# A change to a kernel

A Trainium2 kernel in Tile. Each change is traced through the code before it is run; then its result is given, and at the end why.

## The inputs

The reference program's inputs, by name, type and shape:

~~~text
x: float32 [6250, 128]
src: int32 [100000]
dst: int32 [100000]
edge_attr_16: float32 [100000, 16]
edge_type_8: int32 [100000]
edge_weight1: float32 [100000, 1]
L0_gnn_W_l: float32 [128, 128]
L0_gnn_b_l: float32 [128]
L0_gnn_W_r: float32 [128, 128]
L1_gnn_weight: float32 [8, 128, 128]
L1_gnn_bias: float32 [128]
L2_gnn_W: float32 [5, 256, 256]
L2_gnn_w_ih: float32 [768, 256]
L2_gnn_w_hh: float32 [768, 256]
L2_gnn_b_ih: float32 [768]
L2_gnn_b_hh: float32 [768]
L2_gnn_l0_w: float32 [256, 384]
L2_gnn_l0_b: float32 [256]
L2_gnn_l1_w: float32 [128, 256]
L2_gnn_l1_b: float32 [128]
L3_gnn_eW1: float32 [272, 128]
L3_gnn_eb1: float32 [128]
L3_gnn_eW2: float32 [128, 128]
L3_gnn_eb2: float32 [128]
L3_gnn_nW1: float32 [256, 128]
L3_gnn_nb1: float32 [128]
L3_gnn_nW2: float32 [128, 128]
L3_gnn_nb2: float32 [128]
~~~

## The kernel

This version passes the check below. Parts that the changes do not touch are left out, as marked.

~~~python
# ... lines 1 to 3 stand in the diff
from concourse import mybir
from concourse.masks import make_identity
from concourse._compat import with_exitstack
F32 = mybir.dt.float32
BF16 = mybir.dt.bfloat16
I32 = mybir.dt.int32
AF = mybir.ActivationFunctionType
ALU = mybir.AluOpType
AX = mybir.AxisListType
P = 128
N, E, D = 6250, 100000, 128
NT = (N + P - 1) // P
NPAD = NT * P
EP, EC = 125, E // 125
# ... lines 18 to 22 left out
LNB = 7
LAYERS = 5
# ... lines 25 to 30 left out
US = 128
AL = 8
SU = 22
DW = 512
SLOTS = 18
# ... lines 36 to 41 left out
NK = (E + P - 1) // P
NKP = 7 * P
WB = 56
SG = 7
# ... lines 46 to 54 left out
def place(tc, sort, rows, ps, ident, ones, key_i, keep, last_i, k):
# ... lines 56 to 58 left out
    before = sort.tile([P, P], F32, name=f"before{k}")
    nc.vector.tensor_scalar(before, jp, 0.0, None, op0=ALU.is_gt)
# ... lines 61 to 87 left out
    while s < EC:
        nxt = sort.tile([NT, EC], F32, tag="scan", bufs=2, name=f"scan{k}_{s}")
        nc.vector.tensor_copy(nxt[:, :s], cur[:, :s])
        nc.vector.tensor_add(nxt[:, s:], cur[:, s:], cur[:, :EC - s])
        cur, s = nxt, 2 * s
# ... lines 93 to 111 left out
    end = sort.tile([NT, 1], F32, tag="end", name=f"end{k}")
    nc.vector.tensor_add(end, base, num)
    diag = sort.tile([NT, NT], F32, tag="diag", name=f"diag{k}")
    nc.vector.tensor_scalar(diag, ident[:NT, :NT], end, None, op0=ALU.mult)
# ... lines 116 to 121 left out
    for b in range(NT):
        oh = one_of(b, f"oi{k}_{b}")
        part = pos if b == 0 else sort.tile([EP, EC], F32, tag="part", bufs=2, name=f"part{k}_{b}")
        for h in range(2):
# ... lines 126 to 130 left out
            nc.vector.tensor_mul(part[:, cs], p[:EP, :EH], oh[:, cs])
        if b:
            nc.vector.tensor_add(pos, pos, part)
# ... lines 134 to 139 left out
    row = rows.tile([EP, EC], I32, name=f"row{k}")
# ... lines 141 to 143 left out
def general(ctx: ExitStack, tc: tile.TileContext, a, out):
# ... lines 145 to 167 left out
    with tc.tile_pool(name="sort", bufs=1) as sort:
# ... lines 169 to 190 left out
        def scatter(rec, j, table, row, c, group):
            st = nc.gpsimd.indirect_dma_start(
                out=table, out_offset=bass.IndirectOffsetOnAxis(ap=row[:, c:c + 1], axis=0),
                in_=rec[:, j, :], in_offset=None)
            tc.declare_no_dep(st.ins, group=group, reason="rows of other edges")
            tc.add_to_no_dep_group(group, st.ins)
# ... lines 197 to 200 left out
        nc.vector.scalar_tensor_tensor(rec1[:, :, 2], typ_i, float(NPAD), src_i, op0=ALU.mult, op1=ALU.add)
        nc.vector.tensor_copy(rec1[:, :, 3], wgt)
        for c in range(EC):
            scatter(rec1, c, rec1_d, row1, c, "rec1")
        row2 = place(tc, sort, sort, ps, ident, ones, src_i, keep2, last2, 2)
        CB = 50
        attr = a["edge_attr_16"].rearrange("(p c) k -> p c k", p=EP)
        for c0 in range(0, EC, CB):
            at = sort.tile([EP, CB, 16], F32, tag="at", bufs=2, name=f"at{c0}")
            nc.sync.dma_start(at, attr[:, c0:c0 + CB, :])
            rec2 = sort.tile([EP, CB, R2], F32, tag="rec2", bufs=2, name=f"rec2_{c0}")
            nc.vector.tensor_copy(rec2[:, :, 3:], at)
# ... lines 213 to 217 left out
            for c in range(c0, c0 + CB):
                scatter(rec2, c - c0, rec2_d, row2, c, "rec2")
# ... lines 220 to 222 left out
    xT = node.tile([P, NPAD], F32, name="xT")
# ... lines 224 to 261 left out
    def edge_sums(table, width, idx, sums, name, weighted=False, count=None):
        acc = None
        for g in range(NG):
            p = ps(f"{name}_p{g}")
            full = width
            for j in range(G):
                w = g * G + j
                if count is None:
                    msg = work.tile([P, 256], F32, tag="msg", bufs=12, name=f"{name}_m{w}")
                else:
                    msg = count[w % len(count)]
# ... lines 273 to 307 left out
    with tc.tile_pool(name="l0", bufs=1) as l0:
        sums = dram.tile([NG * P, D + 1], F32, name="sums0")
        ring = []
        for i in range(12):
            t = l0.tile([P, D + 1], F32, name=f"ring{i}")
            nc.vector.memset(t[:, D:D + 1], 1.0)
            ring.append(t)
# ... lines 315 to 317 left out
        edge_sums(a["x"], D, src1, sums, "e0", count=ring)
# ... lines 319 to 354 left out
    with tc.tile_pool(name="l1", bufs=1) as l1:
# ... lines 356 to 383 left out
    with tc.tile_pool(name="l2", bufs=1) as l2:
# ... lines 385 to 402 left out
        for layer in range(LAYERS):
# ... lines 404 to 413 left out
            ks = [0] if layer == 0 else [0, 1]
# ... lines 415 to 418 left out
            for t0, t1 in chunks:
# ... lines 420 to 433 left out
                hold = [xT[:, cs]] if layer == 0 else [hT[:, 0, cs], hT[:, 1, cs]]
# ... lines 435 to 501 left out
    with tc.tile_pool(name="l3", bufs=1) as l3:
# ... lines 503 to 580 left out
        for t0 in range(0, NT, LNB):
            y = l3.tile([P, LNB, D], F32, tag="y", bufs=2, name=f"y{t0}")
            layer_norm(x[:, t0:t0 + LNB, :], t0, y)
            whole = min(LNB, NT - 1 - t0)
# ... lines 585 to 588 left out
def even(ctx: ExitStack, tc: tile.TileContext, a, out, rec_t, row_t, start_d, list_d, x_in, ends):
# ... lines 590 to 613 left out
    steps = [r for t in range(0, NT - 1, 6) for r in (range(t, t + 4), range(t + 4, t + 6))] + [range(NT - 1, NT)]
    dense, sparse = steps[0:16:2], steps[1::2] + steps[16:]
    chunk_of = {t: c for c, ts in enumerate(steps) for t in ts}
    adj_d = [dram.tile([P, NT * DW], BF16, name=f"adj_d{i}") for i in range(len(dense))]
    hT_d = [dram.tile([P, 2 * len(ts) * P], F32, name=f"hT_d{c}") for c, ts in enumerate(steps)]
    listed = [t for ts in sparse for t in ts]
    src_l = const.tile([P, len(listed), SLOTS], I32, name="src_l")
    loc_l = const.tile([P, len(listed), SLOTS], F32, name="loc_l")
    hots = [(i, j) for i in range(len(listed)) for j in range(SLOTS)]
# ... lines 623 to 634 left out
    def play(*events):
        for _, f in sorted((e for es in events for e in es), key=lambda e: e[0]):
            f()
# ... lines 638 to 678 left out
    with tc.tile_pool(name="f0", bufs=1) as l0, \
# ... lines 680 to 692 left out
        XG = 7
# ... lines 694 to 701 left out
        def list_load(i):
            t, n = sparse[i][0], len(sparse[i])
            dst_ls[i] = dst_l = l0.tile([P, 2, SLOTS], I32, tag="dst_l", bufs=3, name=f"dst_l{i}")
            _, at = nc.values_load_multi_w_load_instructions(
# ... lines 706 to 714 left out
        CN = 7
# ... lines 716 to 732 left out
        def counts(b, at, to):
            v = {}
            def row():
                p = ps(f"row_p{b}")
                nc.tensor.matmul(p[:, :CN], ident, zero_c, start=True, stop=False)
                for q in range(RQ):
                    ended = l0.tile([EP, CN * P], BF16, tag="ended", bufs=2, name=f"ended{b}_{q}")
# ... lines 740 to 756 left out
            def first():
# ... lines 758 to 761 left out
                v["T"] = fT = l0.tile([CN, P], F32, tag="firstT", bufs=3, name=f"firstT{b}")
# ... lines 763 to 769 left out
                nc.vector.tensor_sub(nT, nT, v.pop("T"))
# ... lines 771 to 776 left out
            ev = [(at, row)]
# ... lines 778 to 798 left out
                keys[d] = key = l0.tile([P, NSUB], F32, tag="key", bufs=2, name=f"key{d}")
# ... lines 800 to 824 left out
        def stored(d, g):
            ts = slice(XG * g, XG * (g + 1))
# ... lines 827 to 833 left out
        def dense0(d, s):
# ... lines 835 to 843 left out
            if s == NT - 1:
                aggT[dense[d]] = aT = l0.tile([P, DW], F32, tag="aT0", bufs=2, name=f"aT0_{d}")
# ... lines 846 to 859 left out
        def sparse0(k):
# ... lines 861 to 867 left out
            if j == SLOTS - 1:
                sums["t", listed[i]] = ag = l0.tile([P, D], F32, tag="ag0", bufs=3, name=f"ag0_{i}")
                nc.vector.tensor_reduce(ag, p[:, :3 * D].rearrange("p (q d) -> p d q", q=3), AX.X, ALU.add)
                del sums["s", i]
        def turned0(t):
            ts = steps[chunk_of[t]]
            if t == ts[0]:
                aggT[ts] = l0.tile([P, 2 * P], F32, tag="aT0s", bufs=2, name=f"aT0s_{t}")
            j = t - ts[0]
            p = ps(f"agT_p{t}")
            nc.tensor.transpose(p[:, :P], sums.pop(("t", t)), ident)
            nc.scalar.copy(aggT[ts][:, j * P:(j + 1) * P], p[:, :P])
        def post(ts, at, by):
            m, n, r0 = len(ts), len(ts) * P, ts[0] * P
            h = {}
            ev = []
            def rows(d, w=D):
                return d[r0:r0 + n, :].rearrange("(n p) d -> p n d", p=P)
            def load():
                h["xr"] = xr = l0.tile([P, 4, D], F32, tag="xr", bufs=3, name=f"xr{r0}")
                if ts[-1] == NT - 1:
                    nc.vector.memset(xr[:, m - 1, :], 0.0)
                    nc.sync.dma_start(xr[:last, m - 1, :], a["x"][(NT - 1) * P:N, :])
                else:
                    nc.sync.dma_start(xr[:, :m, :], rows(a["x"]))
            def turn(key, name):
                p = ps(f"{name}_p{r0}")
                for j in range(m):
                    nc.tensor.transpose(p[:, j * P:(j + 1) * P], h[key][:, j, :], ident)
                h[name] = xT = l0.tile([P, DW], F32, tag=name, bufs=2, name=f"{name}{r0}")
                nc.scalar.copy(xT[:, :n], p[:, :n])
            def out1():
                aT = aggT.pop(ts)
# ... lines 901 to 904 left out
                for j in range(m):
                    nc.vector.scalar_tensor_tensor(o[:, j, :], p[:, j * D:(j + 1) * D], rc[:, ts[j]:ts[j] + 1], b_l,
# ... lines 907 to 917 left out
            def norm():
                sq = h["x"]
                ss = l0.tile([P, 4], F32, tag="ss", bufs=2, name=f"fss{r0}")
                nc.vector.tensor_reduce(ss[:, :m], sq[:, :m, :], AX.X, ALU.add)
# ... lines 922 to 925 left out
            def normed():
# ... lines 927 to 934 left out
                nc.sync.dma_start(rows(x1_d), x[:, :m, :])
            def product(j, i):
# ... lines 937 to 940 left out
                t = ts[j]
                nc.sync.dma_start(hw_v[t * P:(t + 1) * P, 4 * i:4 * i + 4], ht.rearrange("p (r d) -> p r d", d=D))
            seq = [load, lambda: turn("xr", "xT0"), out1, out2, norm, normed, None, None, lambda: turn("x", "xT1"), None]
            for j in range(m):
                for i in range(2):
                    seq.append(lambda j=j, i=i: product(j, i))
            for k, f in enumerate(seq):
                if f:
                    ev.append((at + (by - at) * k / len(seq), f))
            return ev
        with tc.manual_schedule(engines=FOUR):
# ... lines 952 to 962 left out
            order = [(d, us) for d in range(len(dense))
# ... lines 964 to 967 left out
            events = []
            for g in range(3):
                events.append((0.8, lambda g=g: parts_load(0, g)))
            for d in range(len(dense)):
                mine = [us for e, us in order if e == d]
                for k, us in enumerate(mine):
                    t = d + (k + 0.5) / len(mine)
                    g = order.index((d, us)) + 2
                    nxt = [(order[g][0], u) for u in order[g][1]] if g < len(order) else []
                    if us[0] % SU == 6:
                        b = us[0] // SU * SU + SU
                        events.append((t - 1e-6, lambda d=d, b=b: block_hots(d, b) if b < NSUB else block_hots(d + 1, 0)))
                    events.append((t, lambda d=d, us=us, nxt=nxt: subtiles(d, us, nxt)))
                events.append((d + 0.3, lambda d=d: chunk_rows(d + 1)))
                events.append((d + 0.6, lambda d=d: chunk_keys(d + 1)))
                for g in range(NT // XG):
                    events.append((d + 1 + 0.13 * g, lambda d=d, g=g: stored(d, g)))
                for s in range(NT):
                    events.append((d + 1 + (s + 0.5) / NT, lambda d=d, s=s: dense0(d, s)))
                events += post(dense[d], d + 2.02, d + 2.95 if d < 7 else d + 2.5)
            for b in range(NT // CN):
                events += counts(b, 0.01 + 0.37 * b, 0.01 + 0.37 * min(b + 1, NT // CN - 1) + 0.66)
            for i in range(1, len(sparse)):
                t = 0.3 + 8.2 * 2 * SLOTS * i / len(hots)
                if i > 1:
                    events.append((t - 0.8, lambda i=i: list_load(i)))
                events.append((t - 0.45, lambda i=i: list_locs(i)))
            for k in range(len(hots)):
                t = 0.3 + 8.2 * (k + 0.5) / len(hots)
                events.append((t, lambda k=k: sparse0(k)))
                i, j = hots[k]
                if j == SLOTS - 1:
                    events.append((t + 0.05, lambda i=i: turned0(listed[i])))
                    ts = steps[chunk_of[listed[i]]]
                    if listed[i] == ts[-1]:
                        events += post(ts, t + 0.08, t + 1.0 if i < 13 else t + 0.6)
            for c in range(NC3):
                w0, w1 = (c * K3 + KFULL, (c + 1) * K3) if c < NC3 - 1 else (c * K3, W3)
                events.append((0.5 + c * 0.5, lambda w0=w0, w1=w1: nc.sync.dma_start(
                    rec3_v[:, w0:w1, :], fill3.to_broadcast([P, w1 - w0, R3]))))
            play(events)
    later = ctx.enter_context(tc.tile_pool(name="flater", bufs=1))
    with ExitStack() as ctx1:
        l1 = ctx1.enter_context(tc.tile_pool(name="f1", bufs=1))
# ... lines 1012 to 1020 left out
        whole = E // P
        q = whole // P
        def raw(name, dtype, pad, s):
# ... lines 1024 to 1026 left out
            nc.sync.dma_start(t[:whole - q * P, q, :], s[q * P * P:whole * P].rearrange("(k p) -> k p", p=P))
            nc.sync.dma_start(t[whole - q * P:NK - q * P, q, :E - whole * P],
                              s[whole * P:E].rearrange("(o p) -> o p", o=1))
            return t
        def turned(t, name, dtype, pool=l1):
            r = pool.tile([P, NKP], dtype, name=f"turned_{name}")
            for g in range(0, NKP // P, 4):
                m = min(4, NKP // P - g)
                p = ps(f"turn_{name}{g}")
                for j in range(m):
                    nc.tensor.transpose(p[:, j * P:(j + 1) * P], t[:, g + j, :], ident)
                nc.vector.tensor_copy(r[:, g * P:(g + m) * P], p[:, :m * P])
            return r
# ... lines 1040 to 1044 left out
        nc.vector.scalar_tensor_tensor(f_r, typ_r, float(NPAD), src_r, op0=ALU.mult, op1=ALU.add)
        hwi = turned(f_r, "hw", I32)
        d_r = lt.tile([P, NKP // P, P], F32, name="d_r")
        nc.vector.tensor_copy(d_r, dst_r)
        dst_t = turned(d_r, "dst", F32, lt)
        wgt = turned(wgt_r, "wgt", F32)
# ... lines 1051 to 1055 left out
        for k in range(NK):
            lo, hi = max(8 * k - WB, 0), min(8 * k - WB + P, NPAD)
            for c in range(lo // 512, (hi - 1) // 512 + 1):
                last_k[c] = k
        def layer1(c, p):
            t0, t1 = chunks[c]
            m, n = t1 - t0, (t1 - t0) * P
            rows = [d[t0 * P:t1 * P, :].rearrange("(n p) d -> p n d", p=P) for d in (x1_d, x2_d, tab[0])]
            x = l1.tile([P, 4, D], F32, tag="x1", bufs=2, name=f"x1_{c}")
            nc.sync.dma_start(x[:, :m, :], rows[0])
# ... lines 1066 to 1072 left out
            nc.sync.dma_start(rows[1], x[:, :m, :])
            s2 = l1.tile([P, 4, 2, D], F32R, tag="s2", bufs=2, name=f"s2_{c}")
            halve([s2[:, :m, q, :] for q in range(2)], x[:, :m, :])
            nc.sync.dma_start(rows[2], s2[:, :m].rearrange("p n q d -> p n (q d)").bitcast(F32))
# ... lines 1077 to 1084 left out
        def fused():
            for layer in range(LAYERS):
# ... lines 1087 to 1110 left out
        for t, v, rest in ((dst_i, a["dst"], 0), (src_i, a["src"], NPAD + P)):
# ... lines 1112 to 1133 left out
        CA = 32
        def products():
            for c in range(0, NK, 8):
                if c % CA == 0:
                    n = min(CA, NK - c)
                    raw_at = sort.tile([P, CA, 16], F32, tag="at", name=f"f_at{c}")
# ... lines 1140 to 1142 left out
                    at = sort.tile([P, CA, 4, 16], F32R, tag="at4", bufs=2, name=f"f_at4_{c}")
                    halve([at[:, :n, 0, :], at[:, :n, 2, :]], raw_at[:, :n, :])
                    for q in (1, 3):
                        nc.vector.tensor_copy(at[:, :n, q, :], at[:, :n, q - 1, :].bitcast(F32))
                m = min(8, NK - c)
                p = ps(f"at_p{c}")
                for j in range(0, m, 2):
                    o = c % CA + j
                    nc.tensor.transpose(p[:, j * 64:j * 64 + P], at[:, o:o + 2].rearrange("p c q k -> p (c q k)").bitcast(F32),
# ... lines 1152 to 1170 left out
        for k in range(NK):
# ... lines 1172 to 1182 left out
            lo, hi = max(w0, 0), min(w0 + P, NPAD)
            for c in range(lo // 512, (hi - 1) // 512 + 1):
# ... lines 1185 to 1191 left out
                if k == last_k[c]:
                    layer1(c, sums.pop(c))
        for _ in placed:
            pass
        for _ in made:
            pass
        for _ in fusing:
            pass
    with tc.tile_pool(name="f2", bufs=1) as l2, \
            tc.tile_pool(name="f2p", bufs=1, space=bass.MemoryType.PSUM) as psum:
        def ps(name, tag="g", bufs=4):
            return psum.tile([P, 512], F32, tag=tag, bufs=bufs, name=name)
        whh = load_w(l2, "w_hhT", 2, 6 * D)
        bih = load_c(l2, "b_ih", 6)
        bhh = load_c(l2, "b_hh", 6)
        brz = l2.tile([P, 4], F32, name="f_brz")
        nc.vector.tensor_add(brz, bih[:, :4], bhh[:, :4])
        hs = l2.tile([P, NT, 2, 2, D], F32R, name="hs")
        wfs, abs_, afs, sums, aggT, new, hold, msgs, hot, recs = ({} for _ in range(10))
        AHEAD = 6
        BETWEEN = 30
        apart_by = l2.tile([1, 1], F32, name="apart_by")
        CB = 2
        SG = 2
        NG2 = -(-NT // SG)
        def ab_load(layer, d, g):
            if g >= NG2:
                layer, d, g = (layer, d + 1, g - NG2) if d < 7 else (layer + 1, 0, g - NG2)
            if layer == LAYERS:
                return
            s0, s1 = g * SG, min(g * SG + SG, NT)
            abs_[layer, d, g] = ab = l2.tile([P, SG, DW], BF16, tag="ab", bufs=6, name=f"ab{layer}_{d}_{g}")
            nc.sync.dma_start(ab[:, :s1 - s0, :].rearrange("p s n -> p (s n)"), adj_d[d][:, s0 * DW:s1 * DW])
        def ab_cast(layer, d, g):
            if g >= NG2:
                layer, d, g = (layer, d + 1, g - NG2) if d < 7 else (layer + 1, 0, g - NG2)
            if layer == LAYERS:
                return
            m = min(SG, NT - g * SG)
            afs[layer, d, g] = af = l2.tile([P, SG, DW], F32R, tag="af", bufs=3, name=f"af{layer}_{d}_{g}")
            nc.scalar.copy(af[:, :m, :], abs_.pop((layer, d, g))[:, :m, :])
        def hs_load(layer, g):
            s0, s1 = 7 * g, 7 * g + 7
            rows = tab[table(layer)][s0 * P:s1 * P, :].rearrange("(n p) d -> p n d", p=P)
            if layer == 0:
                for q in range(2):
                    nc.sync.dma_start(hs[:, s0:s1, q, 0, :].bitcast(F32), rows[:, :, q * D:(q + 1) * D])
            else:
                nc.sync.dma_start(hs[:, s0:s1].rearrange("p n q k d -> p n (q k d)").bitcast(F32), rows)
        def table(layer):
            return 0 if layer == 0 else 1 + layer % 2
        def wf_load(layer):
            wfs[layer] = wf = l2.tile([P, 2, 6 * D], F32, tag="wf", bufs=2, name=f"f_wf{layer}")
            nc.sync.dma_start(wf.rearrange("p k n -> p (k n)"), wf_d[layer * P:(layer + 1) * P, :])
        def dense2(layer, d, s):
            ks = [0] if layer == 0 else [0, 1]
            if s == 0:
                for k in ks:
                    sums[layer, d, k] = ps(f"ag_p{layer}_{d}_{k}", "ag", 2)
            g = s // SG
            if s % SG == 0:
                ab_load(layer, d, g + 6)
                ab_cast(layer, d, g + 2)
            for k in ks:
                for q in range(2):
                    nc.tensor.matmul(sums[layer, d, k], hs[:, s, q, k, :], afs[layer, d, g][:, s % SG, :],
                                     start=(s == 0 and q == 0), stop=(s == NT - 1 and q == 1))
            if s % SG == SG - 1 or s == NT - 1:
                del afs[layer, d, g]
            if s == NT - 1:
                aggT[layer, 2 * d] = aT = l2.tile([P, 2, DW], F32, tag="aT", name=f"aT{layer}_{2 * d}")
                for k in ks:
                    nc.scalar.copy(aT[:, k, :], sums.pop((layer, d, k)))
        def fetch(layer, k):
            if k >= len(hots):
                return
            i, j = hots[k]
            w = 2 * D if layer == 0 else 4 * D
            msgs[layer, k] = msg = l2.tile([P, 4 * D], F32R, tag="msg", bufs=AHEAD + 1, name=f"m2_{layer}_{k}")
            gather(msg[:, :w].bitcast(F32), tab[table(layer)], src_l[:, i, j:j + 1])
        def hot2(layer, k):
            if k >= len(hots):
                return
            i, j = hots[k]
            hot[layer, k] = s = l2.tile([P, P], F32R, tag="S", bufs=8, name=f"s2_{layer}_{k}")
            nc.vector.tensor_scalar(s, iota_h, loc_l[:, i, j:j + 1], None, op0=ALU.is_equal)
        def sparse2(layer, k):
            w = D if layer == 0 else 2 * D
            i, j = hots[k]
            fetch(layer, k + AHEAD)
            hot2(layer, k + 6)
            if j == 0:
                sums[layer, "s", i] = ps(f"sp_p{layer}_{i}", "sp", 2)
            p = sums[layer, "s", i]
            nc.tensor.matmul(p[:, :2 * w], hot.pop((layer, k)), msgs.pop((layer, k))[:, :2 * w],
                             start=(j == 0), stop=(j == SLOTS - 1))
            if j == SLOTS - 1:
                sums[layer, "a", i] = ag = l2.tile([P, 2 * D], F32, tag="ag", bufs=2, name=f"ag2_{layer}_{i}")
                nc.vector.tensor_reduce(ag[:, :w], p[:, :2 * w].rearrange("p (q d) -> p d q", q=2), AX.X, ALU.add)
                del sums[layer, "s", i]
        def turned(layer, i):
            ks = [0] if layer == 0 else [0, 1]
            t = listed[i]
            c = chunk_of[t]
            if t == steps[c][0]:
                aggT[layer, c] = l2.tile([P, 2, 2 * P], F32, tag="aTs", bufs=2, name=f"aT{layer}_{c}")
            x = (t - steps[c][0]) * P
            ag = sums.pop((layer, "a", i))
            p = ps(f"agT_p{layer}_{i}")
            for k in ks:
                nc.tensor.transpose(p[:, k * P:(k + 1) * P], ag[:, k * D:(k + 1) * D], ident)
            nc.vector.tensor_copy(aggT[layer, c][:, :len(ks), x:x + P],
                                  p[:, :len(ks) * P].rearrange("p (k n) -> p k n", n=P))
        def hold_load(layer, c):
            n = len(steps[c]) * P
            hold[layer, c] = t = l2.tile([P, 2, DW if n == DW else 2 * P], F32, tag="hold" + ("" if n == DW else "s"),
                                         name=f"hold{layer}_{c}")
            if layer == 0:
# ... lines 1310 to 1316 stand in the diff
            v = {}
            def held():
                v["hold"] = hold.pop((layer, c))
                kind = "" if n == DW else "s"
                new[layer, c] = l2.tile([P, 2, DW if n == DW else 2 * P], F32, tag="new" + kind, name=f"new{nm}")
            def part(name, block, f, of, start, stop):
                ms = slice((2 * block + f) * P, (2 * block + f + 1) * P)
                if start:
                    v[name, f] = ps(f"{name}{nm}_{f}")
                p = v[name, f]
                for i, k in enumerate(ks):
                    if of == "hold":
                        w, src = whh, v["hold"][:, k, :n]
                    else:
                        w, src = wfs[layer], aggT[layer, c][:, k, :n]
                    nc.tensor.matmul(p[:, :n], w[:, k, ms], src, start=(start and i == 0),
                                     stop=(stop and i == len(ks) - 1))
            def r_in(f):
                part("r", 0, f, "agg", False, True)
                v["R", f] = r = l2.tile([P, DW], F32, tag="r", bufs=2, name=f"r_{nm}_{f}")
                nc.scalar.activation(r[:, :n], v.pop(("r", f))[:, :n], AF.Sigmoid, bias=brz[:, f:f + 1])
            def h_in(f):
                part("h", 2, f, "hold", True, True)
            def i_in(f):
                r = v["R", f]
                part("i", 2, f, "agg", True, True)
                nc.vector.scalar_tensor_tensor(r[:, :n], v.pop(("h", f))[:, :n], bhh[:, 4 + f:5 + f], r[:, :n],
                                               op0=ALU.add, op1=ALU.mult)
            def z_in(f):
                r = v["R", f]
                part("z", 1, f, "agg", False, True)
                nc.vector.tensor_add(r[:, :n], r[:, :n], v.pop(("i", f))[:, :n])
                v["Z", f] = z = l2.tile([P, DW], F32, tag="z", name=f"z_{nm}_{f}")
                nc.scalar.activation(z[:, :n], v.pop(("z", f))[:, :n], AF.Sigmoid, bias=brz[:, 2 + f:3 + f])
                v["N", f] = ng = l2.tile([P, DW], F32, tag="ng", name=f"ng_{nm}_{f}")
                nc.scalar.activation(ng[:, :n], r[:, :n], AF.Tanh, bias=bih[:, 4 + f:5 + f])
            def end(f):
                r, z, ng = v.pop(("R", f)), v.pop(("Z", f)), v.pop(("N", f))
                to = new[layer, c][:, f, :n]
                if f in ks:
                    nc.vector.tensor_sub(r[:, :n], v["hold"][:, f, :n], ng[:, :n])
                    nc.vector.tensor_mul(r[:, :n], r[:, :n], z[:, :n])
                    nc.vector.tensor_add(to, r[:, :n], ng[:, :n])
                else:
                    nc.vector.tensor_mul(r[:, :n], z[:, :n], ng[:, :n])
                    nc.vector.tensor_sub(to, ng[:, :n], r[:, :n])
# ... lines 1363 to 1376 stand in the diff
                v = {}
                def turn(g=g, v=v):
                    p = ps(f"hr_p{layer}_{c}_{g}")
                    for k in range(2):
                        nc.tensor.transpose(p[:, k * P:(k + 1) * P], new[layer, c][:, k, g * P:(g + 1) * P], ident)
                    v["r2"] = r2 = l2.tile([P, 2, 2 * D], F32R, tag="r2", bufs=4, name=f"r2_{layer}_{c}_{g}")
                    halve([r2[:, q, :] for q in range(2)], p[:, :2 * D])
                    if g + 1 == len(ts):
                        del new[layer, c]
# ... lines 1386 to 1393 stand in the diff
                return
            recs[b] = rec = l2.tile([P, CB, R3], F32, tag="rec3", bufs=4, name=f"f_rec3_{b}")
            nc.sync.dma_start(rec.rearrange("p c r -> p (c r)"), edge_d[:, b * CB * R3:(b + 1) * CB * R3])
        def scatter(c, apart=False):
            if apart:
                nc.gpsimd.memset(apart_by, 0.0)
            if c % CB == 0:
                rec_load(c // CB + 3)
            st = nc.gpsimd.indirect_dma_start(
                out=rec3_d, out_offset=bass.IndirectOffsetOnAxis(ap=row3[:, c:c + 1], axis=0),
# ... lines 1404 to 1464 stand in the diff
            tc.tile_pool(name="f2mp", bufs=1, space=bass.MemoryType.PSUM) as psum:
        w0 = load_w(l2, "l0_wT", 3, 256)
        b0 = load_c(l2, "l0_b", 2)
        w1 = load_w(l2, "l1_wT", 2, D)
        b1 = all_of(l2, "L2_gnn_l1_b", D)
        for c, ts in enumerate(steps):
            m, n, t0 = len(ts), len(ts) * P, ts[0]
            xT = l2.tile([P, 512], F32, tag="xT2", bufs=3, name=f"xT2_{c}")
# ... lines 1473 to 1493 left out
            layer_norm([h[:, t, :] for t in ts], [h[:, t, :] for t in ts], f"c{c}")
    with tc.tile_pool(name="f3", bufs=1) as l3, \
# ... lines 1496 to 1516 left out
        by_dst = dram.tile([NPAD, D], F32, name="by_dst")
        def turn(t0, t1, name):
# ... lines 1519 to 1524 left out
        for t0, t1 in chunks:
            m = t1 - t0
            xT = turn(t0, t1, "xT3a")
            pr = []
            for i in range(2):
# ... lines 1530 to 1533 left out
                pr.append(p.rearrange("p (t d) -> p t d", d=D)[:, :m, :])
# ... lines 1535 to 1543 left out
        def owners(c, s0, s1):
            n = chunks[c][1] - chunks[c][0]
            return [i for i in range(n)
                    if (i == 0 or s1 > 2048 * i - SPILL) and (i == n - 1 or s0 < 2048 * (i + 1) + SPILL)]
# ... lines 1548 to 1551 left out
        held = [{} for _ in groups]
        sums = {}
        def load(i):
# ... lines 1555 to 1558 left out
            held[i]["rg"] = rg
        def index(i):
            m = groups[i][2]
            rg = held[i]["rg"]
            ix = l3.tile([P, 4], I32, tag="ix", bufs=4, name=f"f_ix{i}")
            nc.vector.tensor_copy(ix[:, :m], rg[:, :m, D])
            kh = l3.tile([P, 4], FP16, tag="kh", bufs=6, name=f"kh{i}")
            nc.vector.tensor_copy(kh[:, :m], rg[:, :m, D + 1])
            held[i].update(ix=ix, kh=kh)
        def fetch(i):
            m = groups[i][2]
            ix = held[i].pop("ix")
            msg = l3.tile([P, 4, D], F32, tag="msg", bufs=8, name=f"f_m3_{i}")
            for j in range(m):
                gather(msg[:, j, :], by_dst, ix[:, j:j + 1])
            held[i]["msg"] = msg
        def add(i):
            m = groups[i][2]
            msg, rg = held[i]["msg"], held[i]["rg"]
            nc.vector.tensor_add(msg[:, :m, :], msg[:, :m, :], rg[:, :m, :D])
        def spread(i):
            m = groups[i][2]
            e = m * P
            msg, kh = held[i].pop("msg"), held[i].pop("kh")
# ... lines 1583 to 1593 left out
            held[i].update(keys=keys, dT=dT)
        def by_owner(i):
            c, g, m, _, _ = groups[i]
            e = m * P
            keys = held[i].pop("keys")
            ohs = []
            for q in owners(c, g * P, g * P + e):
                oh = l3.tile([P, 512], BF16, tag="oh3", bufs=4, name=f"oh3_{i}_{q}")
                nc.vector.tensor_scalar(oh[:, :e], keys[:, :e], own[:, q:q + 1], None, op0=ALU.is_equal)
                ohs.append((q, oh))
            held[i]["ohs"] = ohs
        def first(i):
# ... lines 1606 to 1608 left out
            ohs = held[i].pop("ohs")
# ... lines 1610 to 1613 left out
            held[i]["p_h"] = p_h
        def first_out(i):
            e = groups[i][2] * P
            dT = held[i].pop("dT")
            nc.vector.tensor_tensor(dT[:, :e], held[i].pop("p_h")[:, :e], dT[:, :e], op=ALU.add)
            hs = l3.tile([P, 512], F32, tag="hs", bufs=2, name=f"f_hs{i}")
            nc.scalar.activation(hs[:, :e], dT[:, :e], AF.Silu, bias=eb1)
            held[i]["hs"] = hs
        def second(i):
            e = groups[i][2] * P
            p_m = ps(f"m_p{i}", "m", 1)
            nc.tensor.matmul(p_m[:, :e], e2[:, 0, :], held[i].pop("hs")[:, :e], start=True, stop=True)
            mT = l3.tile([P, 512], F32, tag="mT", bufs=2, name=f"mT{i}")
            nc.scalar.activation(mT[:, :e], p_m[:, :e], AF.Silu, bias=eb2)
            held[i]["mT"] = mT
        def back(i):
            c, g, m, _, _ = groups[i]
            e = m * P
            mT = held[i].pop("mT")
# ... lines 1633 to 1637 left out
            held[i]["ms"] = ms
            hot = []
            for j in range(m):
# ... lines 1641 to 1644 left out
                nc.vector.tensor_scalar(s[:, :a1 - a0], iota_w[:, a0:a1], held[i]["rg"][:, j, D + 1:], None,
                                        op0=ALU.is_equal)
                hot.append((a0, a1, s))
            held[i]["hot"] = hot
            del held[i]["rg"]
        def gathered(i):
# ... lines 1651 to 1655 left out
            ms = held[i].pop("ms")
            for j, (a0, a1, s) in enumerate(held[i].pop("hot")):
                nc.tensor.matmul(sums[c][:, a0:a1], ms[:, j * P:(j + 1) * P], s[:, :a1 - a0],
                                 start=False, stop=(stop and j == m - 1))
            if stop:
                t0, t1 = chunks[c]
                aT = l3.tile([P, 512], F32, tag="aTn", bufs=2, name=f"f_aTn{c}")
                nc.vector.tensor_copy(aT[:, :(t1 - t0) * P], sums.pop(c)[:, :(t1 - t0) * P])
                ended.append((i, c, aT))
# ... lines 1665 to 1687 left out
        ended, node_work = [], []
        with tc.manual_schedule(engines=FOUR):
            last_i = len(groups) - 1
            def at(i, f):
                if 0 <= i <= last_i:
                    f(i)
            for i in range(9):
                at(i, load)
            for i in range(6):
                at(i, index)
            for i in range(5):
                at(i, fetch)
            for i in range(-3, last_i + 4):
                if i >= 0:
                    at(i + 9, load)
                    at(i + 6, index)
                    at(i + 5, fetch)
                at(i + 3, add)
                at(i + 1, by_owner)
                at(i + 2, spread)
                at(i, first)
                at(i, first_out)
                at(i - 1, second)
                at(i - 2, back)
                at(i - 3, gathered)
                while ended:
                    node_work.append(nodes(*ended.pop(0)[1:]))
                if node_work and next(node_work[0], "end") == "end":
                    node_work.pop(0)
# ... lines 1717 to 1719 left out
        for t0 in range(0, NT, LNB):
            y = l3.tile([P, LNB, D], F32, tag="y", bufs=2, name=f"f_y{t0}")
            layer_norm([h[:, t0 + j, :] for j in range(LNB)], [y[:, j, :] for j in range(LNB)], f"d{t0}")
            whole = min(LNB, NT - 1 - t0)
            nc.sync.dma_start(out[t0 * P:(t0 + whole) * P, :].rearrange("(n p) d -> p n d", p=P), y[:, :whole, :])
            if whole < LNB:
                nc.sync.dma_start(out[(NT - 1) * P:N, :], y[:last, LNB - 1, :])
def place_src(tc, sort, ps, ident, key_i, row):
# ... lines 1728 to 1730 left out
    before = sort.tile([P, P], F32, name="g_before")
    nc.vector.tensor_scalar(before, jp, 0.0, None, op0=ALU.is_gt)
# ... lines 1733 to 1759 left out
    while s < NK:
        nxt = sort.tile([NT, NK], F32, tag="scan", bufs=2, name=f"g_scan_{s}")
        nc.vector.tensor_copy(nxt[:, :s], cur[:, :s])
        nc.vector.tensor_add(nxt[:, s:], cur[:, s:], cur[:, :NK - s])
        cur, s = nxt, 2 * s
# ... lines 1765 to 1772 left out
    for b in range(NT):
        oh = one_of(b, f"g_oi{b}")
        part = pos if b == 0 else sort.tile([P, NK], F32, tag="part", bufs=2, name=f"g_part_{b}")
        for i in range(2):
# ... lines 1777 to 1781 left out
            nc.vector.tensor_mul(part[:, cs], p[:, :NK // 2], oh[:, cs])
        if b:
            nc.vector.tensor_add(pos, pos, part)
# ... lines 1785 to 1812 left out
def gnn_kernel(ctx: ExitStack, tc: tile.TileContext, a, out):
# ... lines 1814 to 1826 left out
    with tc.tile_pool(name="prep", bufs=1) as prep, \
# ... lines 1828 to 1846 left out
        NR = 10
# ... lines 1848 to 1863 left out
        for q in range(RQ):
            ended = prep.tile([EP, NR * P], BF16, name=f"ended{q}")
# ... lines 1866 to 1895 left out
        at = prep.tile([NR, P], F32, name="at")
        nc.vector.tensor_copy(at, p_t[:NR, :P])
        at_i = prep.tile([NR, P], I32, name="at_i")
        nc.vector.tensor_scalar(at_i, at, 0.0, float(E), op0=ALU.max, op1=ALU.min)
# ... lines 1900 to 1936 left out
        per = prep.tile([NT, 2], F32, name="per")
# ... lines 1938 to 1941 left out
        before = prep.tile([P, P], F32, name="p_before")
        nc.vector.tensor_scalar(before, jp, 0.0, None, op0=ALU.is_ge)
# ... lines 1944 to 1977 left out
        def table_row(d):
            o = 2 * from_t[d]
            part = rec_d[o:o + 2 * AL * (rows_t - 1) + 2 * US]
# ... lines 1981 to 2042 left out
~~~

## The check

Each version is built for the chip and then run in the instruction-level simulator with its race detector on. The run must end, and the outputs must be finite and agree with the reference within bounds. A version can fail by a data race, a semaphore race, a deadlock, NaN or inf, wrong values, a read of memory that it has not written, or a refusal by the build. The simulator fills memory that was never written with NaN and refuses most reads of bytes that still belong to an earlier tile. Tile gives a tile its slot at its first write; tiles of one tag take their slots in the order in which the code first writes them, while other ready work may be reordered; a deadlock over slots is found when the kernel is built. The race detector takes semaphore waits and drains, with what follows from them, as order. Queue order serves between TensorE's matmuls and transposes, except in the row-tile case below; on another engine it does not order a compute instruction's write after an earlier compute instruction's read, whatever the distance. It also counts as data races, when nothing orders them, two engines on one PSUM bank and 32-partition quadrant, reads included; two matmuls from different row tiles of one tiling mode into one bank and quadrant; and two Pool instructions in which different Q7 cores both read or both write the same 16 partitions, the cores being counted from each operand's start partition. A wait on an engine's compute instruction covers its earlier compute instructions. Most reads of SBUF or PSUM bytes last written under another tensor's name are refused, padding included.

## Change 1, to the kernel above

~~~diff
--- before.py
+++ after.py
@@ -1,3 +1,4 @@
+import heapq
 from contextlib import ExitStack
 import concourse.bass as bass
 import concourse.tile as tile
@@ -1310,7 +1311,7 @@
                 nc.sync.dma_start(t[:, 0, :n], xT_d[:, steps[c][0] * P:steps[c][0] * P + n])
             else:
                 nc.sync.dma_start(t[:, :, :n], hT_d[c].rearrange("p (k n) -> p k n", k=2))
-        def gates(layer, c, at, by):
+        def gates(layer, c):
             ks = [0] if layer == 0 else [0, 1]
             n = len(steps[c]) * P
             nm = f"{layer}_{c}"
@@ -1363,14 +1364,15 @@
             def done():
                 del aggT[layer, c]
                 nc.scalar.dma_start(hT_d[c].rearrange("p (k n) -> p k n", k=2), new[layer, c][:, :, :n])
-            seq = [held]
+            u = len(ks) * n * 4 / 2400
+            halves = []
             for f in range(2):
-                seq += [lambda f=f: part("r", 0, f, "hold", True, False), lambda f=f: r_in(f), lambda f=f: h_in(f),
-                        lambda f=f: i_in(f), lambda f=f: part("z", 1, f, "hold", True, False), lambda f=f: z_in(f),
-                        lambda f=f: end(f)]
-            seq += [None, done]
-            return [(at - 0.12, lambda: hold_load(layer, c))] + [(at + (by - at) * k / len(seq), f) for k, f in enumerate(seq) if f]
-        def rows(layer, c, at, by):
+                halves.append([(0, held)] if f == 0 else [])
+                halves[f] += [(u, lambda f=f: part("r", 0, f, "hold", True, False)), (u, lambda f=f: r_in(f)),
+                              (u, lambda f=f: h_in(f)), (u, lambda f=f: i_in(f)),
+                              (u, lambda f=f: part("z", 1, f, "hold", True, False)), (u, lambda f=f: z_in(f)), (0, lambda f=f: end(f))]
+            return halves, done
+        def rows(layer, c):
             ts = steps[c]
             ev = []
             for g in range(len(ts)):
@@ -1386,8 +1388,7 @@
                 def store(g=g, v=v):
                     nc.scalar.dma_start(tab[table(layer + 1)][(ts[0] + g) * P:(ts[0] + g + 1) * P, :],
                                         v.pop("r2").rearrange("p q d -> p (q d)").bitcast(F32))
-                t = at + (by - at) * g / len(ts)
-                ev += [(t, turn), (t + 0.025, store)]
+                ev += [(2 * g, 0.22, turn), (2 * g + 2.5, 0, store)]
             return ev
         def rec_load(b):
             if b * CB >= NK:
@@ -1404,61 +1405,107 @@
                 in_=recs[c // CB][:, c % CB, :], in_offset=None)
             tc.declare_no_dep(st.ins, group="f_rec3", reason="rows of other edges")
             tc.add_to_no_dep_group("f_rec3", st.ins)
-        S0, SR = 0.6, 0.9
+        S0, X = 50.0, 18.0
         with tc.manual_schedule(engines=FOUR):
-            events = []
-            T = 8
-            def add(t, f):
-                events.append((t, f))
+            due, clock, count, scattered = [], [0.0], [0], [0]
+            def add(t, cost, f):
+                heapq.heappush(due, (t, count[0], cost, f))
+                count[0] += 1
+            def run(until):
+                while due and due[0][0] <= until:
+                    _, _, cost, f = heapq.heappop(due)
+                    f()
+                    clock[0] += cost
+            def scatter_next(apart=False):
+                scatter(scattered[0], apart)
+                scattered[0] += 1
+            jobs, busy, held_new = [], [False], {}
+            def serve():
+                for job in sorted(jobs, key=lambda j: j[:2]):
+                    kind, _, layer, c, halves, done = job
+                    if not busy[0] and (len(halves) < 2 or not held_new.get(kind)):
+                        busy[0], held_new[kind] = True, True
+                        items = halves.pop(0)
+                        gap = (1.9 if kind else 0.9) if layer else (1.5 if kind else 0.7)
+                        for k, (cost, f) in enumerate(items):
+                            add(clock[0] + gap * k, cost, f)
+                        def ended():
+                            busy[0] = False
+                            if not halves:
+                                jobs.remove(job)
+                                add(clock[0] + 1.5, 0, done)
+                                of_kind = [e for e in range(len(steps)) if (e in big) == kind]
+                                nxt = of_kind[of_kind.index(c) + 1:]
+                                if nxt:
+                                    hold_load(layer, nxt[0])
+                                elif layer + 1 < LAYERS:
+                                    hold_load(layer + 1, of_kind[0])
+                                if layer + 1 < LAYERS:
+                                    for t, cost, f in rows(layer, c):
+                                        add(clock[0] + 3.5 + t, cost, f)
+                                add(clock[0] + (3.5 + 2 * len(steps[c]) if layer + 1 < LAYERS else 2), 0, free)
+                            serve()
+                        def free():
+                            held_new[kind] = False
+                            serve()
+                        add(clock[0] + gap * len(items), 0, ended)
+                        break
+            def gate_job(layer, c):
+                jobs.append((c in big, count[0], layer, c, *gates(layer, c)))
+                count[0] += 1
+                serve()
+            def list_tile(layer, k, t):
+                i, j = hots[k]
+                sparse2(layer, k)
+                if layer and k % 7 in (0, 2, 4, 6) and k + AHEAD < len(hots) and scattered[0] < NK:
+                    scatter_next()
+                if j == SLOTS - 1:
+                    add(t + 3, 0.22, lambda: turned(layer, i))
+                    if listed[i] == steps[chunk_of[listed[i]]][-1]:
+                        add(t + 4.5, 0, lambda: gate_job(layer, chunk_of[listed[i]]))
+            big = [chunk_of[ts[0]] for ts in dense]
             for g in range(7):
-                add(-1, lambda g=g: hs_load(0, g))
-            add(-0.9, lambda: wf_load(0))
+                hs_load(0, g)
             for g in range(6):
-                add(-1, lambda g=g: ab_load(0, 0, g))
+                ab_load(0, 0, g)
+            wf_load(0)
             for g in range(2):
-                add(-0.5, lambda g=g: ab_cast(0, 0, g))
+                ab_cast(0, 0, g)
             for b in range(3):
-                add(-0.5, lambda b=b: rec_load(b))
-            scattered = 0
+                rec_load(b)
+            hold_load(0, big[0])
+            hold_load(0, chunk_of[listed[0]])
             for layer in range(LAYERS):
-                o = layer * T
+                ks = 1 if layer == 0 else 2
+                fill = 0.464 * ks
+                begin = clock[0]
+                s0 = begin + (S0 if layer else 0.0)
+                whole = 8 * NT * fill + len(hots) * 0.116 * ks + 12 * ks * NPAD * 4 / 2400 + 0.22 * (NT + len(listed))
+                pitch = 1.9 if layer == LAYERS - 1 else (begin + whole + X - s0) / len(hots)
+                for k in range(AHEAD):
+                    add(s0 - 4, 0, lambda layer=layer, k=k: fetch(layer, k))
+                for k in range(6):
+                    add(s0 - 4, 0, lambda layer=layer, k=k: hot2(layer, k))
+                for k in range(len(hots)):
+                    t = s0 + pitch * (k + 0.5)
+                    add(t, 0.116 * ks, lambda layer=layer, k=k, t=t: list_tile(layer, k, t))
+                if layer < LAYERS - 1:
+                    for k in range(BETWEEN):
+                        add(s0 + pitch * len(hots) - 14 + 36 * k / BETWEEN, 0, lambda: scatter_next(True))
                 for d in range(8):
                     for s in range(NT):
-                        add(o + d + (s + 0.5) / NT, lambda layer=layer, d=d, s=s: dense2(layer, d, s))
-                    events += gates(layer, 2 * d, o + d + 1.005, o + d + 1.305)
-                    if layer < LAYERS - 1:
-                        events += rows(layer, 2 * d, o + d + 1.36, o + d + 1.48)
+                        run(clock[0])
+                        dense2(layer, d, s)
+                        clock[0] += fill
+                        if d == 6 and s == NT // 2 and layer < LAYERS - 1:
+                            wf_load(layer + 1)
+                        if d == 7 and layer < LAYERS - 1 and s % 7 == 6 and s < NT - 7:
+                            add(clock[0] + 2, 0, lambda layer=layer, g=s // 7: hs_load(layer + 1, g))
+                    add(clock[0] + 0.5, 0, lambda layer=layer, d=d: gate_job(layer, big[d]))
                 if layer < LAYERS - 1:
-                    for g in range(6):
-                        add(o + 7 + (g + 1) / 7 + 0.02, lambda layer=layer, g=g: hs_load(layer + 1, g))
-                    add(o + 8.5, lambda layer=layer: hs_load(layer + 1, 6))
-                    add(o + 6.5, lambda layer=layer: wf_load(layer + 1))
-                s0 = S0 if layer else 0.0
-                per = SR if layer else 0.93
-                for k in range(AHEAD):
-                    add(o + s0 - 0.05, lambda layer=layer, k=k: fetch(layer, k))
-                for k in range(6):
-                    add(o + s0 - 0.05, lambda layer=layer, k=k: hot2(layer, k))
-                for k in range(len(hots)):
-                    i, j = hots[k]
-                    t = o + s0 + per * (k + 0.5) / 36
-                    add(t, lambda layer=layer, k=k: sparse2(layer, k))
-                    if layer and k % 7 in (0, 2, 4, 6) and k + AHEAD < len(hots) and scattered < NK:
-                        add(t + 1e-6, lambda c=scattered: scatter(c))
-                        scattered += 1
-                    if j == SLOTS - 1:
-                        add(t + 0.03, lambda layer=layer, i=i: turned(layer, i))
-                        c = chunk_of[listed[i]]
-                        if listed[i] == steps[c][-1]:
-                            events += gates(layer, c, t + 0.05, t + 0.17)
-                            if layer < LAYERS - 1:
-                                events += rows(layer, c, t + 0.2, t + 0.24)
-                if layer < LAYERS - 1:
-                    for k in range(BETWEEN):
-                        add(o + s0 + per * 8.32 + 0.4 * k / BETWEEN, lambda c=scattered: scatter(c, True))
-                        scattered += 1
-            assert scattered == NK, scattered
-            play(events)
+                    add(clock[0] + 48, 0, lambda layer=layer: hs_load(layer + 1, 6))
+            run(1e9)
+            assert scattered[0] == NK and not jobs, scattered[0]
     last3 = ctx.enter_context(tc.tile_pool(name="f3x", bufs=1))
     h = last3.tile([P, NT, D], F32, name="f_h")
     with tc.tile_pool(name="f2m", bufs=1) as l2, \
~~~

### Trace

1. Hunks in order.
 - `import heapq`.
 - `gates` loses `at, by` and returns `halves, done`. It touches tags `new`, `news`, `hold`, `holds`, `r`, `z`, `ng` and PSUM tag `g`.
 - `rows` returns (offset, cost, function). It touches `r2`, `g` and the DRAM tensors `tab`.
 - The static event list becomes a heap with a simulated `clock`, a one-at-a-time gate server, computed scatter indices, and new times for `fetch`, `hs_load`, `hold_load`, `wf_load`.

2. Constants. `steps` has 17 entries: for t = 0, 6, ..., 42 a range of four tiles and one of two, then tile 48 alone. `dense` is chunks 0, 2, ..., 14. `sparse` is chunks 1, 3, ..., 15, 16. `listed` has 17 tiles, so `hots` has 17*18 = 306 entries. `big` is [0, 2, ..., 14], which agrees with `aggT[layer, 2 * d]`.

3. Do closures in `serve` pick up the wrong job? `ended` and `free` read `layer, c, halves, done, job, kind` from the frame of one `serve` call, and `break` ends the loop right after they are set. Each call has its own frame. `jobs.remove(job)` compares tuples whose second field is unique. Closed.

4. Can `z` or `ng` (one slot) or `r` (two) be requested while a reader is still to come? `busy[0]` admits one half at a time, and `ended` sits at gap*len(items), after `end(f)` at gap*(len-1). The heap orders by time, so a later half's writes are emitted after all the reads. Closed by `if not busy[0]`.

5. Can `new` be rewritten before its rows are turned? The last turn for four tiles is at 3.5 + 6 = 9.5 after `ended`, and `free` is at 3.5 + 8 = 11.5. A fresh job needs `not held_new.get(kind)`. In the last layer `done` is at 1.5 and `free` at 2. `hold` is loaded in `ended`, after the previous tile's last read, and `held` pops it later. Both hold.

6. Could `aT` (one slot) be rewritten before the earlier gate's reads are emitted? In layer 0 a big job takes 0.5 + 12 + 10.5 = 23, plus at most about one sparse job of 10.5. A dense pass is 49*0.464 = 22.7 of its own, and the gate's own cost of 10.2, sparse matmuls and the small gate stretch it to about 44. In later layers it is 29 plus sparse halves against more than 66. The copy comes after the reads.

7. Same question for `aTs`. In layer 0 the next chunk's first `turned` follows 18*1.23 = 22 after the previous chunk's last one. The small gate is asked for at t + 4.5 and takes 10.5 once free. Big jobs start near 25.9 + 44d and end near 48.4 + 44d; small jobs arrive near 48 + 44m. The wait is short. No overlap results.

8. Does the new order put every store into `tab` before the reads by the next layer? The old code tied both to layer units; now they hang on `clock`. For layer 0: `whole` = 8*49*0.464 + 306*0.116 + 12*6272*4/2400 + 0.22*66 = 181.9 + 35.5 + 125.4 + 14.5 = 357.3. `begin` = 0 and `s0` = 0, so `pitch` = (357.3 + 18)/306 = 1.2266.

9. The store of tile 48 in layer 0. Its last hot, k = 305, has t = 1.2266*305.5 = 374.7. `gate_job` is added at t + 4.5 = 379.2. The small halves take 8*0.7 + 7*0.7 = 10.5, so `ended` is no earlier than 389.7. `rows` is added at `clock[0] + 3.5 + t`, so the turn is at 393.2 and `store` at 2.5 more: 395.7 at the earliest.

10. The start of layer 1. `begin = clock[0]` is read right after dense pass 7 of layer 0, and `clock` only grows by costs. Those spent by then are bounded:
 - dense, 181.9;
 - big gates 0 to 6, 7*10.24 = 71.7, since the eighth is added only at `clock[0] + 0.5` after the pass;
 - small gates of chunks 1 to 13, 7*5.12 = 35.8, since chunk 15's is due at 1.2266*287.5 + 4.5 = 357.1;
 - hots up to that time, about 272*0.116 = 31.6;
 - turns, about 15*0.22 + 42*0.22 = 12.5.

 The sum is about 333.5. Even if some items slip, the list above is a ceiling near 335. The leftover work in `whole` (the last big gate, chunks 15 and 16) has not been charged yet, which is why `begin` falls about 24 short of 357.

11. The readers in layer 1. `add(s0 - 4, 0, ... fetch(layer, k))` has s0 = begin + 50, so the first six gathers are emitted at about 379.5 to 381. They read `tab[table(1)]`, that is `tab[2]`. `add(clock[0] + 48, 0, ... hs_load(layer + 1, 6))` is emitted near 381.5 to 383 and reads rows 42*128 to 49*128 of `tab[2]`, tile 48 included. Both precede 395.7 by more than 12.
 To reverse this, `begin` would have to reach 395.7 - 46 = 349.7 for the fetches, and step 10's ceiling forbids it.

12. Does some dependency still put the store first? Tile records a dependency against accesses already traced. A read traced before the store becomes a write-after-read for that store, so the read goes first. `run` calls the functions in heap order, so at `hs_load(1, 6)` the store of tile 48 does not exist yet. Nothing printed waits for `jobs` to empty before the load.

13. Were those bytes written earlier? `table(layer)` returns 0 for layer 0, and `1 + layer % 2` otherwise: 2, 1, 2, 1. The printed writers are `rows[2]` into `tab[0]` in `layer1`, and `store` into `tab[table(layer + 1)]`. Layer 0 is the first to store into `tab[2]`, and tile 48's 128 rows are the part not yet stored. The definition of `tab` is left out; no printed line fills it. So the `hs` load takes 128 unwritten DRAM rows, and a gather whose source node is 6144 or above takes such rows too.

14. Other chunks at that boundary. Chunk 15: gate at 357.1, end about 368, last store about 376, before 379.5. Chunk 13 before `hs_load(1, 5)`: gate 312.8, stores up to about 331.5, load near 332; very thin, and possibly a second fault of the same kind.

15. Later layers. `whole` is about 700, `pitch` about 2.18, and the list ends 18 or more after the next `begin`. Chunk 16's gate, asked for at about 22.5 or later, can meet the big half running to 29. Then 13.5 + 6 puts its store around 48 against a fetch at 46. There the table holds finite old rows from layer 3 on, so stale values would follow. This is met later than layer 1.

16. Scatters and the final assert. Indices are taken in order from `scattered[0]`. The per-list rule is unchanged and BETWEEN*4 is added in layers 0 to 3, so the count is that of the old code. No extra finding.

17. Weighing. Slot tags, closures and PSUM use hold. The certain fault on the printed arithmetic is layer 1 loading and gathering `tab[2]` before layer 0 has stored tile 48. It should show as a refused read of unwritten memory; NaN spreading to outputs, or stale values in later layers, rank behind. The doubt left is the unseen definition of `tab`.

Verdict before the run: it reads memory that it has not written, or goes out of bounds (chance of passing: 13 in 100).

### Result

The version produced NaN or inf.

~~~text
NonfiniteError: tab2_697 has 131072 nan elements, 28.57142857142857%
~~~

## Trying a fix

The message counts 131072 NaN elements as 28.57 percent, so the read holds 458752 = 7 * 128 * 512 elements: one `hs_load(1, g)` of `tab[2]`, with two of its seven tiles unstored. Step 14's thin margin fits: `hs_load(1, 5)` covers tiles 35 to 41, and chunk 13 is tiles 40 and 41. That load falls near 331; chunk 13 is asked for at 313, can wait for a big half until 315, ends near 325.5 and stores near 331.5 and 333.5. The added line `add(clock[0] + 2, 0, ... hs_load(layer + 1, g))` ties the load to time alone. Steps 9 to 11 and 15 show the same slip for tile 48, group 6 and the first gathers. A repair must make each reader depend on stores already issued. Longer offsets would not fit before `dense2(layer, 0, s)` needs `hs`, so recorded stores release the loads and the list.

~~~diff
--- before.py
+++ after.py
@@ -1389,4 +1389,5 @@
                     nc.scalar.dma_start(tab[table(layer + 1)][(ts[0] + g) * P:(ts[0] + g + 1) * P, :],
                                         v.pop("r2").rearrange("p q d -> p (q d)").bitcast(F32))
+                    in_tab.add((layer, ts[0] + g))
                 ev += [(2 * g, 0.22, turn), (2 * g + 2.5, 0, store)]
             return ev
@@ -1407,4 +1408,5 @@
             tc.add_to_no_dep_group("f_rec3", st.ins)
         S0, X = 50.0, 18.0
+        in_tab, in_hs = set(), set()
         with tc.manual_schedule(engines=FOUR):
             due, clock, count, scattered = [], [0.0], [0], [0]
@@ -1414,5 +1416,6 @@
             def run(until):
                 while due and due[0][0] <= until:
-                    _, _, cost, f = heapq.heappop(due)
+                    t, _, cost, f = heapq.heappop(due)
+                    clock[0] = max(clock[0], t)
                     f()
                     clock[0] += cost
@@ -1464,4 +1467,27 @@
                     if listed[i] == steps[chunk_of[listed[i]]][-1]:
                         add(t + 4.5, 0, lambda: gate_job(layer, chunk_of[listed[i]]))
+            def hs_when(layer, g):
+                if all((layer - 1, t) in in_tab for t in range(7 * g, 7 * g + 7)):
+                    hs_load(layer, g)
+                    in_hs.add((layer, g))
+                else:
+                    add(clock[0] + 1, 0, lambda: hs_when(layer, g))
+            def start_list(layer, begin, s0, whole, ks):
+                if layer:
+                    if not all((layer - 1, t) in in_tab for t in range(NT)):
+                        add(clock[0] + 1, 0, lambda: start_list(layer, begin, s0, whole, ks))
+                        return
+                    s0 = max(s0, clock[0] + 4)
+                pitch = 1.9 if layer == LAYERS - 1 else (begin + whole + X - s0) / len(hots)
+                for k in range(AHEAD):
+                    fetch(layer, k)
+                for k in range(6):
+                    hot2(layer, k)
+                for k in range(len(hots)):
+                    t = s0 + pitch * (k + 0.5)
+                    add(t, 0.116 * ks, lambda k=k, t=t: list_tile(layer, k, t))
+                if layer < LAYERS - 1:
+                    for k in range(BETWEEN):
+                        add(s0 + pitch * len(hots) - 14 + 36 * k / BETWEEN, 0, lambda: scatter_next(True))
             big = [chunk_of[ts[0]] for ts in dense]
             for g in range(7):
@@ -1482,18 +1508,11 @@
                 s0 = begin + (S0 if layer else 0.0)
                 whole = 8 * NT * fill + len(hots) * 0.116 * ks + 12 * ks * NPAD * 4 / 2400 + 0.22 * (NT + len(listed))
-                pitch = 1.9 if layer == LAYERS - 1 else (begin + whole + X - s0) / len(hots)
-                for k in range(AHEAD):
-                    add(s0 - 4, 0, lambda layer=layer, k=k: fetch(layer, k))
-                for k in range(6):
-                    add(s0 - 4, 0, lambda layer=layer, k=k: hot2(layer, k))
-                for k in range(len(hots)):
-                    t = s0 + pitch * (k + 0.5)
-                    add(t, 0.116 * ks, lambda layer=layer, k=k, t=t: list_tile(layer, k, t))
-                if layer < LAYERS - 1:
-                    for k in range(BETWEEN):
-                        add(s0 + pitch * len(hots) - 14 + 36 * k / BETWEEN, 0, lambda: scatter_next(True))
+                add(s0 - 4, 0, lambda layer=layer, begin=begin, s0=s0, whole=whole, ks=ks:
+                    start_list(layer, begin, s0, whole, ks))
                 for d in range(8):
                     for s in range(NT):
                         run(clock[0])
+                        while layer and d == 0 and s % 7 == 0 and (layer, s // 7) not in in_hs:
+                            run(due[0][0])
                         dense2(layer, d, s)
                         clock[0] += fill
@@ -1501,8 +1520,8 @@
                             wf_load(layer + 1)
                         if d == 7 and layer < LAYERS - 1 and s % 7 == 6 and s < NT - 7:
-                            add(clock[0] + 2, 0, lambda layer=layer, g=s // 7: hs_load(layer + 1, g))
+                            add(clock[0] + 2, 0, lambda layer=layer, g=s // 7: hs_when(layer + 1, g))
                     add(clock[0] + 0.5, 0, lambda layer=layer, d=d: gate_job(layer, big[d]))
                 if layer < LAYERS - 1:
-                    add(clock[0] + 48, 0, lambda layer=layer: hs_load(layer + 1, 6))
+                    add(clock[0] + 48, 0, lambda layer=layer: hs_when(layer + 1, 6))
             run(1e9)
             assert scattered[0] == NK and not jobs, scattered[0]
~~~

Every table load and the first gather of a layer are now emitted only after the stores they need, and `dense2` in pass 0 waits for its `hs` group, so neither unwritten nor old rows can be read. Layer 0's own timing stays. The later lists start a little later with a smaller pitch; scatters still total NK. The risk left is a single slot such as `aTs` rewritten before a delayed gate has read it, or a race that the NaN hid. Chance of passing: 77 in 100.

The patched version passed the check.

The pass confirms that loads and gathers held back until `in_tab` records their stores cure the fault. The `hs_when` and `start_list` guards were not tested apart, and the version was not run on a chip. They give up early gathers where stores run late. The try's "Longer offsets would not fit" is false for group 5: stores end near 333.5, first use is 35 tiles into layer 1. The try's "smaller pitch" does not hold for the last layer, whose pitch stays 1.9. Its "single slot such as `aTs`" is false as well: `aTs` has `bufs=2`, and it is `aT` that has one slot. The reuse of both still rests on times.

## Why change 1 failed

The rule that decides the case comes from the code: a load issued before the store that fills its rows takes what was there. Tile keeps that order, as a write after a read.

The static times protected the passing kernel: chunk 13's last store stands near 6.74 and `hs_load(1, 5)` at 7.88.

A chip would read old HBM bytes too (not run).

The trace in hindsight. The mechanism was right, but the rows it named first are not those of the message. Steps 9 to 13 decided it: loads timed by the clock, stores by the gate server.

Step 14 is false in order: "stores up to about 331.5, load near 332". Two missing tiles put both stores of chunk 13 after the load, likely because of waiting for a busy server, which the step left out. By step 10's sum of 333.5, less 7·0.464 = 3.25, plus 2, the load is due by about 332.3. The step's gate time of 312.8 is also slightly off: 1.2266·251.5 + 4.5 = 313.0.

Step 17 is false: "should show as a refused read of unwritten memory"; it showed as NaN.

Step 13 rested on the left-out definition of `tab`; the NaN settles that the rows were unwritten. The patched version also closes the tile 48 fault and step 15's stale rows: `start_list` waits until `in_tab` holds all NT tiles of the layer before, and `hs_when` waits for the seven tiles of its group.

To carry over. When fixed event times give way to a simulated clock with a job server, compare for every load of a table the latest issue of each store into it, server waiting included, with the load's issue. Where margins are a unit or two, look for an explicit condition such as `in_tab`.
